# A change to a kernel

A Trainium2 kernel in raw Bass. Each change is traced through the code before it is run; then its result is given, and at the end why.

## The inputs

From the reference program:

~~~python
kernel_name = 'mk_conv_attn_hybrid_d2_conv_nchw128_12ba79'
~~~

The reference program's inputs, by name, type and shape:

~~~text
x: float32 [4, 128, 64, 64]
L0_conv_norm_w: float32 [128]
L0_conv_norm_b: float32 [128]
L0_conv_Wq: float32 [128, 128]
L0_conv_bq: float32 [128]
L0_conv_Wk: float32 [128, 128]
L0_conv_bk: float32 [128]
L0_conv_Wv: float32 [128, 128]
L0_conv_bv: float32 [128]
L0_conv_Wo: float32 [128, 128]
L0_conv_bo: float32 [128]
L1_attn_Wq: float32 [128, 128]
L1_attn_bq: float32 [128]
L1_attn_Wk: float32 [128, 128]
L1_attn_bk: float32 [128]
L1_attn_Wv: float32 [128, 128]
L1_attn_bv: float32 [128]
L1_ffn_router_w: float32 [128, 8]
L1_ffn_router_b: float32 [8]
L1_ffn_expert_w: float32 [8, 128, 128]
L1_ffn_expert_b: float32 [8, 128]
~~~

## The kernel

This version passes the check below. Parts that the changes do not touch are left out, as marked.

~~~python
import concourse.bass as bass
from concourse import mybir
from contextlib import ExitStack
def conv_attn_hybrid_kernel(nc, x, norm_w, norm_b, wq, bq, wk, bk, wv, bv_rows, wo, bo,
                            l1_wqT, l1_bq, l1_wkvT, l1_bkv_rows, router_w, router_b_rows,
                            expert_w, expert_b3, c_ident, c_center, c_mean, c_group, c_sel, c_lower,
                c_edges, out):
    fp32, bf16, fp16, i32 = mybir.dt.float32, mybir.dt.bfloat16, mybir.dt.float16, mybir.dt.int32
    ALU = mybir.AluOpType
    ACT = mybir.ActivationFunctionType
    AX = mybir.AxisListType
    B, C, N = x.shape
    P = 128
    T = 512
    NCH = N // T
    KT = N // P
    GROUP_CH = 4
    NP = KT // 2
    E = router_w.shape[1]
    GPARTS = 3
    NB = N // 256
    GN_EPS = LN_EPS = 1e-5
    XHAT_MAX = float(GROUP_CH * N) ** 0.5
    TOP = 32768.0
    RSQRT_SEED = float(0x5F3759DF)
    RSQRT_STEPS = 12
    LAG = 3
    SETUP_STEPS = 13
    PREP_STEPS = 20
    GATE_STEPS = 15
    ctx = ExitStack()
    with ctx:
        def sb(name, shape, dt=fp32):
            return ctx.enter_context(nc.sbuf_tensor(name, shape, dt))
        def pb(name, shape):
            return ctx.enter_context(nc.psum_tensor(name, shape, fp32))
        def sem(name):
            return ctx.enter_context(nc.semaphore(name))
        ident = sb("ident", [P, P])
# ... lines 40 to 70 left out
        cabs = sb("cabs", [P, 4])
        most = sb("most", [P, 1])
        bound = sb("bound", [P, 2])
        amr = sb("amr", [2, 1])
        amd = sb("amd", [2, 2])
        ag = sb("ag", [P, 2])
        pw = sb("pw", [P, 2])
        ipw = sb("ipw", [P, 2])
        sc = sb("sc", [P, 1])
        acc = sb("acc", [P, 2, T])
        mx = acc[:, 0, :]
        mq = sb("mq", [P, 4])
        dgm = sb("dgm", [P, 4, P])
        rs = sb("rs", [P, 2 * T])
        rl = sb("rl", [P, 4])
        dgl = sb("dgl", [P, 4, P])
        osb = sb("osb", [P, T])
        tt = sb("tt", [P, 2, T])
        xc = sb("xc", [P, T])
        sq = sb("sq", [P, T])
# ... lines 91 to 109 left out
        SB = 3
        psS = pb("psS", [P, SB, T])
# ... lines 112 to 114 left out
        ps1 = pb("ps1", [P, T])
        ps2 = pb("ps2", [P, T])
        consts_loaded, consts_made, x_loaded = sem("consts_loaded"), sem("consts_made"), sem("x_loaded")
        setup_step, abs_made, bounds_made, bounds_turned, bounds_shared = (
            sem(n) for n in ("setup_step", "abs_made", "bounds_made", "bounds_turned", "bounds_shared"))
        prep_step, group_summed, h_ready = sem("prep_step"), sem("group_summed"), sem("h_ready")
        q_made, k_made, v_made = sem("q_made"), sem("k_made"), sem("v_made")
        high_parts, low_parts, v_stored = sem("high_parts"), sem("low_parts"), sem("v_stored")
        scores_ready, scores_copied, max_taken, shifted = (
            sem(n) for n in ("scores_ready", "scores_copied", "max_taken", "shifted"))
        probs_ready, pv_done, rows_added = sem("probs_ready"), sem("pv_done"), sem("rows_added")
        max_folded, max_turned, query_max, max_diag, max_spread = (
            sem(n) for n in ("max_folded", "max_turned", "query_max", "max_diag", "max_spread"))
        sums_ready, sums_inverted, sums_diag, sums_spread = (
            sem(n) for n in ("sums_ready", "sums_inverted", "sums_diag", "sums_spread"))
        heads_copied, heads_normed, heads_mixed, layer0_out = (
            sem(n) for n in ("heads_copied", "heads_normed", "heads_mixed", "layer0_out"))
        centered, center_copied, squared, var_ready, rsqrt_step, ln_diag, ln_spread, normed = (
            [sem(f"{n}{k}") for k in range(2)] for n in
            ("centered", "center_copied", "squared", "var_ready", "rsqrt_step", "ln_diag", "ln_spread", "normed"))
        l1_q_made, l1_q_stored, l1_kv_made, l1_kv_stored, edges_masked, block_summed, window_added = (
            sem(n) for n in ("l1_q_made", "l1_q_stored", "l1_kv_made", "l1_kv_stored", "edges_masked",
# ... lines 137 to 143 left out
        n_const = [0]
        def walk(eng, prepare, first_scores, chunk, side):
            def image(b, n0, first):
                prepare(b, n0)
                first_scores(b, n0)
                if first:
                    for c in range(NCH - 2):
                        chunk(b, c, c, c % 2, 2)
                else:
                    chunk(b, 0, n0, 0, 2)
                    chunk(b, 1, n0 + 1, 1, 2)
                    with eng.Fori(1, NCH // 2 - 1) as twos:
                        c = twos * 2
                        chunk(b, c, n0 + c, 0, 2)
                        chunk(b, c + 1, n0 + c + 1, 1, 2)
                chunk(b, NCH - 2, n0 + NCH - 2, 0, 1)
                chunk(b, NCH - 1, n0 + NCH - 1, 1, 0)
            image(0, 0, True)
            with eng.Fori(1, B) as b:
                image(b, b * NCH, False)
            for n in range(B * NCH, B * NCH + LAG):
                for j in range(NP + 1):
                    side(n, n % NCH, n % 2, j)
        def has(n, lag):
            return not isinstance(n, int) or lag <= n < B * NCH + lag
        def tile_in_image(c, back):
            return (c - back) % NCH if isinstance(c, int) else c - back
        @block.sync
        def _(sp):
            def const(dst, src):
                sp.dma_start(dst, src).then_inc(consts_loaded, 16)
                n_const[0] += 16
            for i, v in enumerate((norm_w, norm_b, bq, bk, bo, l1_bq)):
                const(cols[:, i:i + 1], v)
            for dst, src in ((group, c_group), (wq_s, wq), (wk_s, wk), (wv_s, wv), (bv_s, bv_rows)):
                const(dst[:, :], src)
            def load_x(b, t):
                tile = slice(t * T, (t + 1) * T)
                sp.dma_start(xs[:, tile], x[bass.ds(b, 1), :, tile].rearrange("a c n -> (a c) n")).then_inc(x_loaded, 16)
            def next_x(b, t):
                sp.wait_ge(layer0_out, b * NCH + t + 1)
                load_x(b + 1, t)
            def store(m, b, j):
                sp.wait_ge(result_ready, m + 1)
                sp.dma_start(out[bass.ds(b, 1), :, j * T:(j + 1) * T].rearrange("a c n -> (a c) n"),
                             ob[:, :]).then_inc(stored, 16)
            for t in range(NCH):
                load_x(0, t)
            for dst, src in ((ident, c_ident), (center, c_center), (wo_s, wo), (lower, c_lower), (wq1_s, l1_wqT),
                             (wkv1_s, l1_wkvT), (bkv1_s, l1_bkv_rows), (rw_s, router_w), (rb_s, router_b_rows),
                             (eb_s, expert_b3), (meancol, c_mean)):
                const(dst[:, :], src)
            const(self32, c_sel)
            const(edges[:, :, :].rearrange("p a n -> p (a n)"), c_edges)
            const(ew_s[:, :, :], expert_w.rearrange("e d c -> d e c"))
            for t in range(NCH):
                next_x(0, t)
                if t >= LAG - 1:
                    store(t - LAG + 1, 0, t - LAG + 1)
            with sp.Fori(1, B - 1) as b:
                for t in range(NCH):
                    next_x(b, t)
                    m = t - LAG + 1
                    store(b * NCH + m, b if m >= 0 else b - 1, m % NCH)
            for m in range((B - 1) * NCH - LAG + 1, B * NCH):
                store(m, m // NCH, m % NCH)
            sp.wait_ge(stored, 16 * B * NCH)
        CONSTS = n_const[0]
        @block.gpsimd
        def _(pool):
            nc.gpsimd.memset(ones[:, :], 1.0).then_inc(consts_made, 1)
            def ln_diagonal(k, m):
                pool.wait_ge(rsqrt_step[k], RSQRT_STEPS * m + RSQRT_STEPS)
                if not (isinstance(m, int) and m == 0):
                    pool.wait_ge(ln_spread[k], m)
                nc.gpsimd.tensor_tensor(dgn[:, :, :], ident[:, :].unsqueeze(1).to_broadcast([P, 4, P]),
                                        rsm[k][:, 3, :].unsqueeze(2).to_broadcast([P, 4, P]),
                                        ALU.mult).then_inc(ln_diag[k], 1)
            def add_rows(n, j):
                pool.wait_ge(probs_ready, NP * n + j + 1)
                if j == 1:
                    if not (isinstance(n, int) and n == 0):
                        pool.wait_ge(sums_ready, n)
                    a = st[:, 0, :]
                else:
                    pool.wait_ge(rows_added, NP * n + j - 1)
                    a = rs[:, :]
                nc.gpsimd.tensor_tensor(rs[:, :], a, st[:, j, :], ALU.add).then_inc(rows_added, 1)
            def fold_rows(n):
                pool.wait_ge(rows_added, NP * n + NP - 1)
                nc.gpsimd.tensor_tensor(rs[:, 0:T], rs[:, 0:T], rs[:, T:2 * T], ALU.add).then_inc(rows_added, 1)
            def mask_edges(m):
                pool.wait_ge(l1_kv_stored, 2 * m + 2)
                for s in (0, 1):
                    last = nc.gpsimd.tensor_tensor(v3[:, :, 2 * s, :], v3[:, :, 1, :],
                                                   edges[:, s, :].unsqueeze(2).to_broadcast([P, 4, P]), ALU.mult)
                last.then_inc(edges_masked, 1)
            def side(n, c, par, j):
                if j == 3 and has(n, 1):
                    ln_diagonal(0, n - 1)
                if j == 8 and has(n, 1):
                    mask_edges(n - 1)
                if j == NP and has(n, 2):
                    ln_diagonal(1, n - 2)
            def chunk(b, c, n, par, ahead):
                for j in range(NP):
                    if j:
                        add_rows(n, j)
                    side(n, c, par, j)
                fold_rows(n)
                side(n, c, par, NP)
            pool.wait_ge(consts_loaded, CONSTS)
            walk(pool, lambda b, n0: None, lambda b, n0: None, chunk, side)
        @block.scalar
        def _(act):
            act.wait_ge(consts_loaded, CONSTS)
            nc.scalar.activation(sel[:, :, :].rearrange("p a n -> p (a n)"), self32, ACT.Copy).then_inc(consts_made, 1)
            nc.scalar.activation(identb[:, :], ident[:, :], ACT.Copy).then_inc(consts_made, 1)
            nc.scalar.activation(wabs[:, 0, :], wq_s[:, :], ACT.Abs).then_inc(abs_made, 1)
            nc.scalar.activation(wabs[:, 1, :], wk_s[:, :], ACT.Abs).then_inc(abs_made, 1)
            nc.scalar.activation(cabs[:, :], cols[:, 0:4], ACT.Abs).then_inc(abs_made, 1)
            act.wait_ge(setup_step, SETUP_STEPS)
            def prepare(b, n0):
                for t in range(NCH):
                    i = NCH * b + t
# ... lines 269 to 275 left out
            def copy_scores(n, k, first):
                act.wait_ge(scores_ready, KT * n + k + 1)
                if not first:
                    act.wait_ge(pv_done, NP * (n - 1) + k // 2 + 1)
                    act.wait_ge(rows_added, NP * (n - 1) + max(k // 2, 1))
                nc.scalar.activation(st[:, k // 2, (k % 2) * T:(k % 2 + 1) * T], psS[:, k % SB, :],
                                     ACT.Copy).then_inc(scores_copied, 1)
            def exponentiate(n, j):
                act.wait_ge(shifted, NP * n + j + 1)
                nc.scalar.activation(st[:, j, :], st[:, j, :], ACT.Exp, scale=sc[:, :]).then_inc(probs_ready, 1)
            def first_scores(b, n0):
                for k in range(KT):
                    copy_scores(n0, k, True)
            def ln_center(k, m):
                act.wait_ge(centered[k], m + 1)
                nc.scalar.activation(xc[:, :], ps0[:, :], ACT.Copy).then_inc(center_copied[k], 1)
                act.wait_ge(center_copied[k], m + 1)
                nc.scalar.activation(sq[:, :], xc[:, :], ACT.Square).then_inc(squared[k], 1)
            def l1_query(m, par):
                act.wait_ge(l1_q_made, m + 1)
                nc.scalar.activation(q1[:, par, :], ps0[:, :], ACT.Identity, bias=bq1_c).then_inc(l1_q_stored, 1)
            def scale_window(m, j, tiles_added):
                act.wait_ge(window_added, 4 * tiles_added)
                nc.scalar.activation(mcur[:, :, :].rearrange("p a n -> p (a n)"),
                                     mst[:, bass.ds((2 * j + 1) * P, 2 * P)], ACT.Copy,
                                     scale=float(C) ** -0.5).then_inc(window_scaled, 1)
            def exp_logits(m):
                act.wait_ge(gate_step, GATE_STEPS * m + 3)
                nc.scalar.activation(ex[:, :, :], em[:, :, :], ACT.Exp).then_inc(exps_made, 1)
            def store_gates(m):
                act.wait_ge(gates_turned, m + 1)
                nc.scalar.activation(gT[:, :], ps2[0:GPARTS * E, 0:T // 2].bitcast(bf16), ACT.Copy).then_inc(gates_stored, 1)
                act.wait_ge(gates_stored, 2 * m + 1)
                nc.scalar.activation(gTf, gT[:, :], ACT.Copy).then_inc(gates_stored, 1)
            def copy_heads(n):
                act.wait_ge(pv_done, NP * n + NP)
                nc.scalar.activation(osb[:, :], psO[:, :], ACT.Copy).then_inc(heads_copied, 1)
            def side(n, c, par, j):
                if has(n, 1):
                    if j == 1:
                        ln_center(0, n - 1)
                    if j == 5:
                        l1_query(n - 1, 1 - par)
                if has(n, 2):
                    if j == 12:
                        scale_window(n - 2, tile_in_image(c, 2), min(n, B * NCH) if isinstance(n, int) else n)
                    if j == 14:
                        ln_center(1, n - 2)
                if has(n, 3):
                    if j == 1:
                        exp_logits(n - 3)
                    if j == 4:
                        store_gates(n - 3)
            def chunk(b, c, n, par, ahead):
                for j in range(3):
                    exponentiate(n, j)
                for j in range(NP):
                    if ahead:
                        copy_scores(n + 1, 2 * j, False)
                        copy_scores(n + 1, 2 * j + 1, False)
                    side(n, c, par, j)
                    if j + 3 < NP:
                        exponentiate(n, j + 3)
                copy_heads(n)
            walk(act, prepare, first_scores, chunk, side)
        @block.vector
        def _(dve):
            v = nc.vector
            dve.wait_ge(consts_loaded, CONSTS)
            def rsqrt(var, s, step, base, k0):
                def link(ins):
                    ins.then_inc(step, 1)
                    link.k += 1
                    dve.wait_ge(step, base + link.k)
                link.k = k0
                link(v.tensor_scalar(s[1].bitcast(i32), s[0].bitcast(i32), 1, None, ALU.logical_shift_right))
                link(v.tensor_scalar(s[3].bitcast(i32), s[1].bitcast(i32), -1.0, RSQRT_SEED, ALU.mult, ALU.add))
                for _ in range(3):
                    link(v.tensor_tensor(s[1], s[3], s[3], ALU.mult))
                    link(v.scalar_tensor_tensor(s[2], s[1], -0.5, s[0], ALU.mult, ALU.mult))
                    link(v.scalar_tensor_tensor(s[3], s[2], 1.5, s[3], ALU.add, ALU.mult))
                return link.k
            def setup():
                k = 0
                def link(ins):
                    nonlocal k
                    ins.then_inc(setup_step, 1)
                    k += 1
                    dve.wait_ge(setup_step, k)
                dve.wait_ge(abs_made, 3)
                link(v.scalar_tensor_tensor(most[:, :], cabs[:, 0:1], XHAT_MAX, cabs[:, 1:2], ALU.mult, ALU.add))
                dve.wait_ge(bounds_made, 1)
                link(v.tensor_tensor(bound[:, :], ps0[:, 0:2], cabs[:, 2:4], ALU.add))
                dve.wait_ge(bounds_turned, 1)
                link(v.tensor_reduce(amr[:, :], ps0[0:2, 0:P], AX.X, ALU.max))
                link(v.tensor_scalar(amd[:, :], ident[0:2, 0:2], amr[:, :], None, ALU.mult))
                dve.wait_ge(bounds_shared, 1)
                link(v.tensor_scalar(ag[:, :], ps0[:, 0:2], 1e-15, 1.0 / TOP, ALU.max, ALU.mult))
                link(v.reciprocal(ipw[:, :], ag[:, :]))
                link(v.tensor_scalar(pw[:, :].bitcast(i32), ipw[:, :].bitcast(i32), 0x7F800000, None, ALU.bitwise_and))
                link(v.reciprocal(ipw[:, :], pw[:, :]))
                link(v.tensor_scalar(sc[:, :], ipw[:, 0:1], ipw[:, 1:2], float(C) ** -0.5, ALU.mult, ALU.mult))
                link(v.tensor_scalar(wq_s[:, :], wq_s[:, :], pw[:, 0:1], None, ALU.mult))
                link(v.tensor_scalar(wk_s[:, :], wk_s[:, :], pw[:, 1:2], None, ALU.mult))
                link(v.tensor_scalar(bq_c, bq_c, pw[:, 0:1], None, ALU.mult))
                link(v.tensor_scalar(bk_c, bk_c, pw[:, 1:2], None, ALU.mult))
                assert k == SETUP_STEPS, k
            setup()
            def prepare(b, n0):
                base = PREP_STEPS * b
                k = 0
                def link(ins):
                    nonlocal k
                    ins.then_inc(prep_step, 1)
                    k += 1
                    dve.wait_ge(prep_step, base + k)
                dve.wait_ge(x_loaded, 16 * NCH * (b + 1))
                for t in range(NCH):
                    last = v.bn_stats(bstats[:, t, :], xs[:, t * T:(t + 1) * T])
                if not isinstance(b, int):
                    dve.wait_ge(window_scaled, n0 - 2)
                link(last)
                v.memset(mst[:, 0:2 * P], 0.0).then_inc(prep_step, 1)
                k += 1
                link(v.bn_aggr(chst[:, :], bstats[:, :, :].rearrange("p a n -> p (a n)")))
                link(v.scalar_tensor_tensor(chst[:, 1:2], chst[:, 0:1], chst[:, 0:1], chst[:, 1:2], ALU.mult, ALU.add))
                dve.wait_ge(group_summed, b + 1)
                link(v.tensor_copy(gst[:, :], ps1[:, 0:2]))
                s = [gsm[:, i:i + 1] for i in range(8)]
                link(v.scalar_tensor_tensor(s[4], gst[:, 0:1], gst[:, 0:1], gst[:, 1:2], ALU.mult, ALU.subtract))
                link(v.tensor_scalar(s[0], s[4], -1.0, GN_EPS, ALU.mult, ALU.add))
                k = rsqrt(None, s, prep_step, base, k)
                link(v.tensor_tensor(s[5], s[3], gw_c, ALU.mult))
                link(v.scalar_tensor_tensor(s[6], gst[:, 0:1], s[5], gb_c, ALU.mult, ALU.subtract))
                if not isinstance(b, int):
                    dve.wait_ge(pv_done, NP * n0)
                    dve.wait_ge(rows_added, NP * n0)
                def normalise(t):
                    tile = slice(t * T, (t + 1) * T)
                    v.tensor_scalar(h[:, tile], xs[:, tile], s[5], s[6], ALU.mult, ALU.subtract).then_inc(h_ready, 1)
                assert k == PREP_STEPS, k
                normalise(0)
                normalise(1)
                for t in range(NCH):
# ... lines 420 to 424 left out
                    v.tensor_tensor(vs[:, 4 * t:4 * t + 4, :], (ps1, ps2)[t % 2][:, :].rearrange("p (a n) -> p a n", a=4),
                                    bv_s[:, :].unsqueeze(1).to_broadcast([P, 4, P]), ALU.add).then_inc(v_stored, 1)
                    dve.wait_ge(high_parts, 2 * i + 1)
                    v.scalar_tensor_tensor(kl[:, tile], (psS[:, 2, :], psM[:, :])[t % 2], bk_c, kh[:, tile], ALU.add,
                                           ALU.subtract).then_inc(low_parts, 1)
                    dve.wait_ge(high_parts, 2 * i + 2)
                    v.scalar_tensor_tensor(ql[:, tile], psS[:, t % 2, :], bq_c, qh[:, tile], ALU.add,
                                           ALU.subtract).then_inc(low_parts, 1)
            def take_max(n, k):
                dve.wait_ge(scores_copied, KT * n + k + 1)
                half = acc[:, k % 2, :]
                if k < 2:
                    v.tensor_copy(half, psS[:, k % SB, :]).then_inc(max_taken, 1)
                else:
                    dve.wait_ge(max_taken, KT * n + k - 1)
                    v.tensor_tensor(half, psS[:, k % SB, :], half, ALU.max).then_inc(max_taken, 1)
            def fold_max(n):
                dve.wait_ge(max_taken, KT * n + KT)
                v.tensor_tensor(mx, acc[:, 0, :], acc[:, 1, :], ALU.max).then_inc(max_folded, 1)
            def diagonal(dst, col):
                return v.tensor_tensor(dst[:, :, :], ident[:, :].unsqueeze(1).to_broadcast([P, 4, P]),
                                       col.unsqueeze(2).to_broadcast([P, 4, P]), ALU.mult)
            def query_maxima(n):
                dve.wait_ge(max_turned, n + 1)
                v.tensor_reduce(mq[:, :].unsqueeze(2), ps1[:, :].rearrange("p (a n) -> p a n", a=4), AX.X,
                                ALU.max).then_inc(query_max, 1)
                dve.wait_ge(query_max, n + 1)
                if not (isinstance(n, int) and n == 0):
                    dve.wait_ge(max_spread, n)
                diagonal(dgm, mq[:, :]).then_inc(max_diag, 1)
            def invert_sums(n):
                dve.wait_ge(sums_ready, n + 1)
                v.reciprocal(rl[:, :], ps2[:, 0:4]).then_inc(sums_inverted, 1)
                dve.wait_ge(sums_inverted, n + 1)
                if not (isinstance(n, int) and n == 0):
                    dve.wait_ge(sums_spread, n)
                diagonal(dgl, rl[:, :]).then_inc(sums_diag, 1)
            def norm_heads(n):
                dve.wait_ge(sums_spread, n + 1)
                dve.wait_ge(heads_copied, n + 1)
                v.tensor_tensor(osb[:, :], ps2[:, :], osb[:, :], ALU.mult).then_inc(heads_normed, 1)
            def residual(c, n, par):
                dve.wait_ge(heads_mixed, n + 1)
                v.scalar_tensor_tensor(tt[:, par, :], ps1[:, :], bo_c, xs[:, bass.ds(c * T, T)], ALU.add,
                                       ALU.add).then_inc(layer0_out, 1)
            def shift(n, j):
                if j == 0:
                    dve.wait_ge(max_spread, n + 1)
                pair = st[:, j, :].rearrange("p (a n) -> p a n", a=2)
                v.tensor_tensor(pair, pair, psM[:, :].unsqueeze(1).to_broadcast([P, 2, T]),
                                ALU.subtract).then_inc(shifted, 1)
            def first_scores(b, n0):
                for k in range(KT):
                    take_max(n0, k)
                fold_max(n0)
                query_maxima(n0)
            def ln_rsqrt(k, m):
                dve.wait_ge(var_ready[k], m + 1)
                s = [rsm[k][:, i, :] for i in range(4)]
                base = RSQRT_STEPS * m
                v.tensor_scalar(s[0], ps0[:, 0:4], LN_EPS, None, ALU.add).then_inc(rsqrt_step[k], 1)
                dve.wait_ge(rsqrt_step[k], base + 1)
                assert rsqrt(None, s, rsqrt_step[k], base, 1) == RSQRT_STEPS
            def ln_scale(k, m, dst):
                dve.wait_ge(ln_spread[k], m + 1)
                v.tensor_tensor(dst[:, :], ps0[:, :], xc[:, :], ALU.mult).then_inc(normed[k], 1)
            def l1_keys_values(m, i):
                dve.wait_ge(l1_kv_made, 2 * m + i + 1)
                kv = ps0[:, :].rearrange("p (a n) -> p a n", a=2)
                v.tensor_tensor(k3[:, 2 * i:2 * i + 2, :], kv[:, :, 0:P],
                                bkv1_s[:, 0:P].unsqueeze(1).to_broadcast([P, 2, P]), ALU.add)
                v.tensor_tensor(v3[:, 2 * i:2 * i + 2, 1, :], kv[:, :, P:2 * P],
                                bkv1_s[:, P:2 * P].unsqueeze(1).to_broadcast([P, 2, P]), ALU.add).then_inc(l1_kv_stored, 1)
            def add_windows(m, j, i):
                dve.wait_ge(block_summed, 2 * m + i + 1)
                if i:
                    dve.wait_ge(window_added, 4 * m + 2)
                slot = (2 * j + i) * P
                have = mst[:, bass.ds(slot, 2 * P)]
                v.tensor_tensor(have, ps0[:, 0:2 * P], have, ALU.add).then_inc(window_added, 1)
                v.tensor_copy(mst[:, bass.ds(slot + 2 * P, P)], ps0[:, 2 * P:3 * P]).then_inc(window_added, 1)
            def l1_residual(m, par):
                dve.wait_ge(attended, m + 1)
                if not (isinstance(m, int) and m == 0):
                    dve.wait_ge(result_ready, m)
                v.tensor_tensor(t1[:, :], ps0[:, :], tt[:, par, :], ALU.add).then_inc(t1_ready, 1)
            def gate_chain(m, k0):
                def link(ins):
                    ins.then_inc(gate_step, 1)
                    link.k += 1
                    dve.wait_ge(gate_step, GATE_STEPS * m + link.k)
# ... lines 516 to 548 left out
            def gate_input(m, e):
                dve.wait_ge(gate_spread, E * m + e + 1)
                if e >= 2:
                    dve.wait_ge(expert_done, E * m + e - 1)
                v.tensor_tensor(zg[:, e % 2, :], ps2[:, :], z[:, :], ALU.mult).then_inc(gated, 1)
            def result(m):
                dve.wait_ge(expert_done, E * m + E)
                if not (isinstance(m, int) and m == 0):
                    dve.wait_ge(stored, 16 * m)
                v.tensor_tensor(ob[:, :], ps1[:, :], t1[:, :], ALU.add).then_inc(result_ready, 1)
            def side(n, c, par, j):
                if has(n, 1):
                    if j == 2:
                        ln_rsqrt(0, n - 1)
                    if j == 4:
                        ln_scale(0, n - 1, y)
                    if j in (6, 7):
                        l1_keys_values(n - 1, j - 6)
                    if j in (9, 10):
                        add_windows(n - 1, tile_in_image(c, 1), j - 9)
                if has(n, 3):
                    if j == 0:
                        ln_scale(1, n - 3, z)
                    if j == 1:
                        gate_logits(n - 3)
                    if j == 2:
                        gate_weights(n - 3)
                    if 5 <= j < 5 + E:
                        gate_input(n - 3, j - 5)
                    if j == 13:
                        result(n - 3)
                if has(n, 2):
                    if j == 13:
                        l1_residual(n - 2, par)
                    if j == 15:
                        ln_rsqrt(1, n - 2)
            def chunk(b, c, n, par, ahead):
                for j in range(4):
                    shift(n, j)
                if not (isinstance(c, int) and c == 0):
                    residual(c - 1, n - 1, 1 - par)
                for j in range(NP):
                    if ahead:
                        take_max(n + 1, 2 * j)
                        take_max(n + 1, 2 * j + 1)
                    side(n, c, par, j)
                    if j + 4 < NP:
                        shift(n, j + 4)
                if ahead:
                    fold_max(n + 1)
                    query_maxima(n + 1)
                invert_sums(n)
                norm_heads(n)
                if not ahead:
                    residual(c, n, par)
            walk(dve, prepare, first_scores, chunk, side)
        @block.tensor
        def _(pe):
            mm = nc.tensor.matmul
            pe.wait_ge(consts_loaded, CONSTS)
            pe.wait_ge(consts_made, 3)
            pe.wait_ge(abs_made, 3)
            pe.wait_ge(setup_step, 1)
            for i in range(2):
                last = mm(ps0[:, i:i + 1], wabs[:, i, :], most[:, :], start=True, stop=True)
            last.then_inc(bounds_made, 1)
            pe.wait_ge(setup_step, 2)
            mm(ps0[0:2, 0:P], bound[:, :], ident[:, :], start=True, stop=True).then_inc(bounds_turned, 1)
            pe.wait_ge(setup_step, 4)
            mm(ps0[:, 0:2], ones[0:2, :], amd[:, :], start=True, stop=True).then_inc(bounds_shared, 1)
            pe.wait_ge(setup_step, SETUP_STEPS)
            def prepare(b, n0):
                pe.wait_ge(prep_step, PREP_STEPS * b + 4)
                mm(ps1[:, 0:2], group[:, :], chst[:, :], start=True, stop=True).then_inc(group_summed, 1)
                for t in range(NCH):
                    i = NCH * b + t
# ... lines 625 to 628 left out
                    for u in range(4):
                        last = mm((ps1, ps2)[t % 2][:, u * P:(u + 1) * P], h[:, t * T + u * P:t * T + (u + 1) * P],
                                  wv_s[:, :], start=True, stop=True)
                    last.then_inc(v_made, 1)
                    if t >= 2:
                        pe.wait_ge(low_parts, 2 * i - 2)
                    mm((psS[:, 2, :], psM[:, :])[t % 2], wk_s[:, :], h[:, tile], start=True, stop=True).then_inc(k_made, 1)
                    mm(psS[:, t % 2, :], wq_s[:, :], h[:, tile], start=True, stop=True).then_inc(q_made, 1)
            def scores(n, c, k, after_image=False):
                if k >= SB:
                    pe.wait_ge(max_taken, KT * n + k - SB + 1)
                elif not after_image:
                    pe.wait_ge(max_taken, KT * (n - 1) + KT - (KT - 1 - k) % SB)
                qs = bass.ds(c * T, T)
                key = slice(k * P, (k + 1) * P)
                dst = psS[:, k % SB, :]
                mm(dst, kh[:, key], qh[:, qs], start=True, stop=False)
                mm(dst, kh[:, key], ql[:, qs], start=False, stop=False)
                mm(dst, kl[:, key], qh[:, qs], start=False, stop=True).then_inc(scores_ready, 1)
            def values(n, j):
                pe.wait_ge(probs_ready, NP * n + j + 1)
                if j == 0 and not (isinstance(n, int) and n == 0):
                    pe.wait_ge(heads_copied, n)
                for u in range(2):
                    last = mm(psO[:, :], vs[:, 2 * j + u, :], st[:, j, u * T:(u + 1) * T],
                              start=(j == 0 and u == 0), stop=(j == NP - 1 and u == 1))
                last.then_inc(pv_done, 1)
            def turn_max(n):
                pe.wait_ge(max_folded, n + 1)
                for u in range(4):
                    last = nc.tensor.transpose(ps1[:, u * P:(u + 1) * P], mx[:, u * P:(u + 1) * P], ident[:, :])
                last.then_inc(max_turned, 1)
            def spread_max(n):
                pe.wait_ge(max_diag, n + 1)
                mm(psM[:, :], ones[:, :], dgm[:, :, :].rearrange("p a n -> p (a n)"), start=True,
                   stop=True).then_inc(max_spread, 1)
            def sum_rows(n):
                pe.wait_ge(rows_added, NP * n + NP)
                for u in range(4):
                    last = mm(ps2[:, u:u + 1], rs[:, u * P:(u + 1) * P], ones[:, 0:1], start=True, stop=True)
                last.then_inc(sums_ready, 1)
            def spread_sums(n):
                pe.wait_ge(sums_diag, n + 1)
                mm(ps2[:, :], ones[:, :], dgl[:, :, :].rearrange("p a n -> p (a n)"), start=True,
                   stop=True).then_inc(sums_spread, 1)
            def mix_heads(n):
                pe.wait_ge(heads_normed, n + 1)
                mm(ps1[:, :], wo_s[:, :], osb[:, :], start=True, stop=True).then_inc(heads_mixed, 1)
            def first_scores(b, n0):
                pe.wait_ge(low_parts, 2 * NCH * b + 2 * NCH)
                pe.wait_ge(v_stored, NCH * b + NCH)
                for k in range(KT):
                    scores(n0, 0, k, True)
                turn_max(n0)
                for k in range(SB):
                    scores(n0 + 1, 1, k)
                spread_max(n0)
            def ln_center(k, m, src, ready):
                pe.wait_ge(ready, m + 1)
                if k == 0 and not (isinstance(m, int) and m < 2):
                    pe.wait_ge(normed[1], m - 1)
                mm(ps0[:, :], center[:, :], src, start=True, stop=True).then_inc(centered[k], 1)
            def ln_variance(k, m):
                pe.wait_ge(squared[k], m + 1)
                for u in range(4):
                    last = mm(ps0[:, u:u + 1], sq[:, u * P:(u + 1) * P], meancol[:, :], start=True, stop=True)
                last.then_inc(var_ready[k], 1)
            def ln_spread_rsqrt(k, m):
                pe.wait_ge(ln_diag[k], m + 1)
                mm(ps0[:, :], ones[:, :], dgn[:, :, :].rearrange("p a n -> p (a n)"), start=True,
                   stop=True).then_inc(ln_spread[k], 1)
            def l1_queries(m):
                pe.wait_ge(normed[0], m + 1)
                mm(ps0[:, :], wq1_s[:, :], y[:, :], start=True, stop=True).then_inc(l1_q_made, 1)
            def l1_keys_values(m, i):
                pe.wait_ge(l1_q_stored, m + 1)
                if i:
                    pe.wait_ge(l1_kv_stored, 2 * m + 1)
                for u in range(2):
                    last = mm(ps0[:, 2 * u * P:2 * (u + 1) * P], y[:, (2 * i + u) * P:(2 * i + u + 1) * P],
                              wkv1_s[:, :], start=True, stop=True)
                last.then_inc(l1_kv_made, 1)
            def l1_block(m, i):
                pe.wait_ge(edges_masked, m + 1)
                if i:
                    pe.wait_ge(window_added, 4 * m + 2)
                for u in range(2):
                    last = mm(ps0[:, 0:3 * P], k3[:, 2 * i + u, :],
                              v3[:, 2 * i + u, :, :].rearrange("p a n -> p (a n)"), start=(u == 0), stop=(u == 1))
                last.then_inc(block_summed, 1)
            def l1_attend(m, par):
                pe.wait_ge(window_scaled, m + 1)
                pe.wait_ge(l1_q_stored, m + 1)
                for i in range(2):
                    last = mm(ps0[:, 2 * i * P:2 * (i + 1) * P], mcur[:, i, :], q1[:, par, 2 * i * P:2 * (i + 1) * P],
                              start=True, stop=True)
                last.then_inc(attended, 1)
            def router(m):
                pe.wait_ge(normed[1], m + 1)
                for u in range(4):
                    last = mm(ps2[:, u * E:(u + 1) * E], z[:, u * P:(u + 1) * P], rw_s[:, :], start=True, stop=True)
                last.then_inc(logits_made, 1)
            def turn_gates(m):
                pe.wait_ge(gate_step, GATE_STEPS * m + GATE_STEPS)
                dst = ps2[0:GPARTS * E, 0:T // 2].bitcast(bf16)
                for u in range(4):
                    last = nc.tensor.transpose(dst[:, u * P:(u + 1) * P], g24[:, u, :], identb[:, :])
                last.then_inc(gates_turned, 1)
            def expert_bias(m):
                pe.wait_ge(gates_stored, 2 * m + 2)
                mm(ps1[:, :], eb_s[:, :], gTf, start=True, stop=False)
            def spread_gate(m, e):
                if e:
                    pe.wait_ge(gated, E * m + e)
                mm(ps2[:, :], sel[:, e, :], gT[:, :], start=True, stop=True).then_inc(gate_spread, 1)
            def expert(m, e):
                pe.wait_ge(gated, E * m + e + 1)
                mm(ps1[:, :], ew_s[:, e, :], zg[:, e % 2, :], start=False, stop=(e == E - 1)).then_inc(expert_done, 1)
            def side(n, c, par, j):
                if has(n, 3):
                    if j == 0:
                        ln_spread_rsqrt(1, n - 3)
                    if j == 1:
                        router(n - 3)
                    if j == 4:
                        turn_gates(n - 3)
                    if j == 5:
                        expert_bias(n - 3)
                        spread_gate(n - 3, 0)
                    if 5 < j < 5 + E:
                        spread_gate(n - 3, j - 5)
                        expert(n - 3, j - 6)
                    if j == 5 + E:
                        expert(n - 3, E - 1)
                if has(n, 1):
                    if j == 1:
                        ln_center(0, n - 1, tt[:, 1 - par, :], layer0_out)
                    if j == 2:
                        ln_variance(0, n - 1)
                    if j == 4:
                        ln_spread_rsqrt(0, n - 1)
                    if j == 5:
                        l1_queries(n - 1)
                    if j in (6, 7):
                        l1_keys_values(n - 1, j - 6)
                    if j in (9, 10):
                        l1_block(n - 1, j - 9)
                if has(n, 2):
                    if j == 13:
                        l1_attend(n - 2, par)
                    if j == 14:
                        ln_center(1, n - 2, t1[:, :], t1_ready)
                    if j == 15:
                        ln_variance(1, n - 2)
            def chunk(b, c, n, par, ahead):
                side(n, c, par, 0)
                for j in range(NP):
                    values(n, j)
                    if j == 0 and not (isinstance(c, int) and c == 0):
                        mix_heads(n - 1)
                    if ahead:
                        for k in (2 * j, 2 * j + 1):
                            if k >= SB:
                                scores(n + 1, c + 1, k)
                    if j:
                        side(n, c, par, j)
                if ahead:
                    turn_max(n + 1)
                if ahead == 2:
                    for k in range(SB):
                        scores(n + 2, c + 2, k)
                sum_rows(n)
                if ahead:
                    spread_max(n + 1)
                spread_sums(n)
                if not ahead:
                    mix_heads(n)
            walk(pe, prepare, first_scores, chunk, side)
def kernel(**inputs):
    import numpy as np
    import concourse.bacc as bacc
    from concourse.bass_utils import run_bass_kernel_spmd
    def arr(name):
        return np.ascontiguousarray(inputs[name])
    def col(name):
        return arr(name).reshape(-1, 1)
    def rows(a, n=128):
        return np.ascontiguousarray(np.broadcast_to(a.reshape(1, -1), (n, a.size)))
    x = arr("x")
    b, c, hh, ww = x.shape
    e = inputs["L1_ffn_router_w"].shape[1]
    f = np.float32
    group = np.zeros((c, c), f)
    for g in range(0, c, 4):
        group[g:g + 4, g:g + 4] = 0.25
    center = np.full((c, c), -1.0 / c, f)
    center[np.arange(c), np.arange(c)] = 1.0 - 1.0 / c
    sel = np.zeros((3 * e, e * 128), f)
    lower = np.zeros((e, e), f)
    for i in range(e):
        for part in range(3):
            sel[part * e + i, i * 128:(i + 1) * 128] = 1.0
        lower[i, :i] = 1.0
    edges = np.ones((128, 2, 4), f)
    edges[127, 0, 1::2] = 0.0
    edges[0, 1, 0::2] = 0.0
    w1 = "L1_attn_W"
    arrays = {
        "x_in": x.reshape(b, c, hh * ww),
        "norm_w": col("L0_conv_norm_w"), "norm_b": col("L0_conv_norm_b"),
        "wq": arr("L0_conv_Wq"), "bq": col("L0_conv_bq"),
        "wk": arr("L0_conv_Wk"), "bk": col("L0_conv_bk"),
        "wv": arr("L0_conv_Wv"), "bv_rows": rows(arr("L0_conv_bv")),
        "wo": arr("L0_conv_Wo"), "bo": col("L0_conv_bo"),
        "l1_wqT": np.ascontiguousarray(arr(w1 + "q").T), "l1_bq": col("L1_attn_bq"),
        "l1_wkvT": np.ascontiguousarray(np.concatenate([arr(w1 + "k").T, arr(w1 + "v").T], axis=1)),
        "l1_bkv_rows": rows(np.concatenate([arr("L1_attn_bk"), arr("L1_attn_bv")])),
        "router_w": arr("L1_ffn_router_w"), "router_b_rows": rows(arr("L1_ffn_router_b")),
        "expert_w": arr("L1_ffn_expert_w"),
        "expert_b3": np.ascontiguousarray(np.tile(arr("L1_ffn_expert_b"), (3, 1))),
        "c_ident": np.eye(128, dtype=f), "c_center": center,
        "c_mean": np.full((128, 1), 1.0 / c, f), "c_group": group,
        "c_sel": sel, "c_lower": rows(lower), "c_edges": edges.reshape(128, 8),
    }
    nc = bacc.Bacc("TRN2", target_bir_lowering=False, num_devices=1)
    args = [nc.dram_tensor(n, a.shape, mybir.dt.float32, kind="ExternalInput").ap() for n, a in arrays.items()]
    args.append(nc.dram_tensor("out", (b, c, hh * ww), mybir.dt.float32, kind="ExternalOutput").ap())
    conv_attn_hybrid_kernel(nc, *args)
    r = run_bass_kernel_spmd(nc, [arrays], core_ids=[0])
    return r.results[0]["out"].reshape(b, c, hh, ww)
~~~

## The check

Each version is built for the chip and then run in the instruction-level simulator with its race detector on. The run must end, and the outputs must be finite and agree with the reference within bounds. A version can fail by a data race, a semaphore race, a deadlock, NaN or inf, wrong values, a read of memory that it has not written, or a refusal by the build. The simulator fills memory that was never written with NaN and refuses most reads of bytes that still belong to an earlier tile. The race detector takes semaphore waits and drains, with what follows from them, as order. Queue order serves between TensorE's matmuls and transposes, except in the row-tile case below; on another engine it does not order a compute instruction's write after an earlier compute instruction's read, whatever the distance. It also counts as data races, when nothing orders them, two engines on one PSUM bank and 32-partition quadrant, reads included; two matmuls from different row tiles of one tiling mode into one bank and quadrant; and two Pool instructions in which different Q7 cores both read or both write the same 16 partitions, the cores being counted from each operand's start partition. A wait on an engine's compute instruction covers its earlier compute instructions. Most reads of SBUF or PSUM bytes last written under another tensor's name are refused, padding included.

## Change 1, to the kernel above

~~~diff
--- before.py
+++ after.py
@@ -77,8 +77,7 @@
         pw = sb("pw", [P, 2])
         ipw = sb("ipw", [P, 2])
         sc = sb("sc", [P, 1])
-        acc = sb("acc", [P, 2, T])
-        mx = acc[:, 0, :]
+        acc = sb("acc", [P, T])
         mq = sb("mq", [P, 4])
         dgm = sb("dgm", [P, 4, P])
         rs = sb("rs", [P, 2 * T])
@@ -123,8 +122,8 @@
         scores_ready, scores_copied, max_taken, shifted = (
             sem(n) for n in ("scores_ready", "scores_copied", "max_taken", "shifted"))
         probs_ready, pv_done, rows_added = sem("probs_ready"), sem("pv_done"), sem("rows_added")
-        max_folded, max_turned, query_max, max_diag, max_spread = (
-            sem(n) for n in ("max_folded", "max_turned", "query_max", "max_diag", "max_spread"))
+        max_turned, query_max, max_diag, max_spread = (
+            sem(n) for n in ("max_turned", "query_max", "max_diag", "max_spread"))
         sums_ready, sums_inverted, sums_diag, sums_spread = (
             sem(n) for n in ("sums_ready", "sums_inverted", "sums_diag", "sums_spread"))
         heads_copied, heads_normed, heads_mixed, layer0_out = (
@@ -239,9 +238,9 @@
                                                    edges[:, s, :].unsqueeze(2).to_broadcast([P, 4, P]), ALU.mult)
                 last.then_inc(edges_masked, 1)
             def side(n, c, par, j):
-                if j == 3 and has(n, 1):
+                if j == 4 and has(n, 1):
                     ln_diagonal(0, n - 1)
-                if j == 8 and has(n, 1):
+                if j == 9 and has(n, 1):
                     mask_edges(n - 1)
                 if j == NP and has(n, 2):
                     ln_diagonal(1, n - 2)
@@ -312,9 +311,9 @@
                 nc.scalar.activation(osb[:, :], psO[:, :], ACT.Copy).then_inc(heads_copied, 1)
             def side(n, c, par, j):
                 if has(n, 1):
-                    if j == 1:
+                    if j == 2:
                         ln_center(0, n - 1)
-                    if j == 5:
+                    if j == 6:
                         l1_query(n - 1, 1 - par)
                 if has(n, 2):
                     if j == 12:
@@ -432,15 +431,11 @@
                                            ALU.subtract).then_inc(low_parts, 1)
             def take_max(n, k):
                 dve.wait_ge(scores_copied, KT * n + k + 1)
-                half = acc[:, k % 2, :]
-                if k < 2:
-                    v.tensor_copy(half, psS[:, k % SB, :]).then_inc(max_taken, 1)
+                if k == 0:
+                    v.tensor_copy(acc[:, :], psS[:, k % SB, :]).then_inc(max_taken, 1)
                 else:
-                    dve.wait_ge(max_taken, KT * n + k - 1)
-                    v.tensor_tensor(half, psS[:, k % SB, :], half, ALU.max).then_inc(max_taken, 1)
-            def fold_max(n):
-                dve.wait_ge(max_taken, KT * n + KT)
-                v.tensor_tensor(mx, acc[:, 0, :], acc[:, 1, :], ALU.max).then_inc(max_folded, 1)
+                    dve.wait_ge(max_taken, KT * n + k)
+                    v.tensor_tensor(acc[:, :], psS[:, k % SB, :], acc[:, :], ALU.max).then_inc(max_taken, 1)
             def diagonal(dst, col):
                 return v.tensor_tensor(dst[:, :, :], ident[:, :].unsqueeze(1).to_broadcast([P, 4, P]),
                                        col.unsqueeze(2).to_broadcast([P, 4, P]), ALU.mult)
@@ -476,7 +471,6 @@
             def first_scores(b, n0):
                 for k in range(KT):
                     take_max(n0, k)
-                fold_max(n0)
                 query_maxima(n0)
             def ln_rsqrt(k, m):
                 dve.wait_ge(var_ready[k], m + 1)
@@ -558,14 +552,14 @@
                 v.tensor_tensor(ob[:, :], ps1[:, :], t1[:, :], ALU.add).then_inc(result_ready, 1)
             def side(n, c, par, j):
                 if has(n, 1):
-                    if j == 2:
+                    if j == 3:
                         ln_rsqrt(0, n - 1)
-                    if j == 4:
+                    if j == 5:
                         ln_scale(0, n - 1, y)
-                    if j in (6, 7):
-                        l1_keys_values(n - 1, j - 6)
-                    if j in (9, 10):
-                        add_windows(n - 1, tile_in_image(c, 1), j - 9)
+                    if j in (7, 8):
+                        l1_keys_values(n - 1, j - 7)
+                    if j in (10, 11):
+                        add_windows(n - 1, tile_in_image(c, 1), j - 10)
                 if has(n, 3):
                     if j == 0:
                         ln_scale(1, n - 3, z)
@@ -583,23 +577,32 @@
                     if j == 15:
                         ln_rsqrt(1, n - 2)
             def chunk(b, c, n, par, ahead):
-                for j in range(4):
-                    shift(n, j)
-                if not (isinstance(c, int) and c == 0):
-                    residual(c - 1, n - 1, 1 - par)
+                behind = not (isinstance(c, int) and c == 0)
+                shift(n, 0)
+                shift(n, 1)
+                if behind:
+                    invert_sums(n - 1)
+                shift(n, 2)
+                side(n, c, par, 0)
+                if behind:
+                    norm_heads(n - 1)
+                shift(n, 3)
                 for j in range(NP):
                     if ahead:
                         take_max(n + 1, 2 * j)
                         take_max(n + 1, 2 * j + 1)
-                    side(n, c, par, j)
+                    if behind and j == 1:
+                        residual(c - 1, n - 1, 1 - par)
+                    if 0 < j < NP - 1:
+                        side(n, c, par, j)
                     if j + 4 < NP:
                         shift(n, j + 4)
                 if ahead:
-                    fold_max(n + 1)
                     query_maxima(n + 1)
-                invert_sums(n)
-                norm_heads(n)
+                side(n, c, par, NP - 1)
                 if not ahead:
+                    invert_sums(n)
+                    norm_heads(n)
                     residual(c, n, par)
             walk(dve, prepare, first_scores, chunk, side)
         @block.tensor
@@ -654,9 +657,9 @@
                               start=(j == 0 and u == 0), stop=(j == NP - 1 and u == 1))
                 last.then_inc(pv_done, 1)
             def turn_max(n):
-                pe.wait_ge(max_folded, n + 1)
+                pe.wait_ge(max_taken, KT * n + KT)
                 for u in range(4):
-                    last = nc.tensor.transpose(ps1[:, u * P:(u + 1) * P], mx[:, u * P:(u + 1) * P], ident[:, :])
+                    last = nc.tensor.transpose(ps1[:, u * P:(u + 1) * P], acc[:, u * P:(u + 1) * P], ident[:, :])
                 last.then_inc(max_turned, 1)
             def spread_max(n):
                 pe.wait_ge(max_diag, n + 1)
@@ -725,6 +728,7 @@
                 last.then_inc(attended, 1)
             def router(m):
                 pe.wait_ge(normed[1], m + 1)
+                pe.wait_ge(heads_normed, m + LAG)
                 for u in range(4):
                     last = mm(ps2[:, u * E:(u + 1) * E], z[:, u * P:(u + 1) * P], rw_s[:, :], start=True, stop=True)
                 last.then_inc(logits_made, 1)
@@ -761,18 +765,18 @@
                     if j == 5 + E:
                         expert(n - 3, E - 1)
                 if has(n, 1):
-                    if j == 1:
+                    if j == 2:
                         ln_center(0, n - 1, tt[:, 1 - par, :], layer0_out)
-                    if j == 2:
+                    if j == 3:
                         ln_variance(0, n - 1)
-                    if j == 4:
+                    if j == 5:
                         ln_spread_rsqrt(0, n - 1)
-                    if j == 5:
+                    if j == 6:
                         l1_queries(n - 1)
-                    if j in (6, 7):
-                        l1_keys_values(n - 1, j - 6)
-                    if j in (9, 10):
-                        l1_block(n - 1, j - 9)
+                    if j in (7, 8):
+                        l1_keys_values(n - 1, j - 7)
+                    if j in (10, 11):
+                        l1_block(n - 1, j - 10)
                 if has(n, 2):
                     if j == 13:
                         l1_attend(n - 2, par)
@@ -781,10 +785,13 @@
                     if j == 15:
                         ln_variance(1, n - 2)
             def chunk(b, c, n, par, ahead):
+                behind = not (isinstance(c, int) and c == 0)
                 side(n, c, par, 0)
                 for j in range(NP):
                     values(n, j)
-                    if j == 0 and not (isinstance(c, int) and c == 0):
+                    if behind and j == 0:
+                        spread_sums(n - 1)
+                    if behind and j == 1:
                         mix_heads(n - 1)
                     if ahead:
                         for k in (2 * j, 2 * j + 1):
@@ -797,11 +804,11 @@
                 if ahead == 2:
                     for k in range(SB):
                         scores(n + 2, c + 2, k)
-                sum_rows(n)
                 if ahead:
                     spread_max(n + 1)
-                spread_sums(n)
+                sum_rows(n)
                 if not ahead:
+                    spread_sums(n)
                     mix_heads(n)
             walk(pe, prepare, first_scores, chunk, side)
 def kernel(**inputs):
~~~

### Trace

1. Hunks in order.
 - `acc` shrinks from [P, 2, T] to [P, T]; `mx` goes.
 - Semaphore `max_folded` goes.
 - Pool `side`: `ln_diagonal(0)` moves to j=4, `mask_edges` to 9.
 - Activation `side`: `ln_center(0)` moves to 2, `l1_query` to 6.
 - `take_max`: one chain over `acc`; `fold_max` goes, also from `first_scores`.
 - Vector `side`: layer-1 steps move one j later.
 - Vector `chunk`: `invert_sums(n-1)` and `norm_heads(n-1)` move into the next chunk's head; `side(...,0)` comes earlier, `residual` goes to j=1, `side(...,NP-1)` follows `query_maxima`.
 - `turn_max` waits on `max_taken` and reads `acc`.
 - `router` gains `pe.wait_ge(heads_normed, m + LAG)`.
 - Tensor `side`: the same shift of one j.
 - Tensor `chunk`: `spread_sums(n-1)` at j=0, `mix_heads(n-1)` at j=1, `sum_rows` after `spread_max`.

2. The maximum chain. For k=0 `tensor_copy` writes `acc`; k≥1 first waits `max_taken >= KT*n + k`, so k=1 waits for one increment, k=2 for two, k=KT-1 for KT-1. Each read of `acc` follows the completed write. Can k=0 of tile n+1 overwrite `acc` while the tensor engine transposes tile n? `query_maxima(n)` is earlier on the vector queue and waits `max_turned >= n + 1`. That closes it. `turn_max` waits `KT*n + KT`, the final link. No remaining printed line names `mx`, `max_folded` or `fold_max`.

3. Bank `ps1`. Its users are `turn_max`, `mix_heads`, and the expert group. `mix_heads(n-1)` at j=1 overwrites the transposed maxima of n; `spread_max(n)`, earlier on the tensor queue, waited `max_diag`, which follows `query_max`. `expert_bias` at j=5 overwrites what `residual(n-1)` reads; `ln_center(0, n-1)` at j=2 waits `layer0_out >= n`. `turn_max(n+1)` overwrites what `result(n-3)` reads at j=13; the last `take_max(n+1, ...)` at j=15 is later on the vector engine, and a wait on it covers earlier ones. With ahead=0, `mix_heads(n)` waits `heads_normed`, also later than `result`. Ordered.

4. Bank `ps2`. `sum_rows(n-1)` writes four columns, `invert_sums(n-1)` reads them in chunk n after `sums_ready`, `spread_sums(n-1)` writes the bank after `sums_diag`, `norm_heads(n-1)` reads after `sums_spread`. The next writer is `router(n-3)` at j=1, and with m=n-3 its new wait asks `heads_normed >= n`, exactly the read of n-1. Later `sum_rows(n)` follows `expert(n-3, E-1)`, which waited on the last `gated`. During chunks the bank is ordered; the inner reads of `gate_logits` and `gate_weights` are left out and not guessed at.

5. `osb` and `psO`. Can `copy_heads(n)` overwrite `osb` before `mix_heads(n-1)` has read it? `copy_heads(n)` waits `pv_done >= NP*n + NP`, from `values(n, 15)`, issued after `mix_heads(n-1)` at j=1; the TensorE page of the Trainium skill says matmuls start and complete in program order. `values(n,0)` still waits `heads_copied >= n`. Closed.

6. Bank `ps0` and layer 1. `ln_scale(1, n-3)` reads `ps0` and `xc` at side 0; `ln_center(0, n-1)` at j=2 waits `normed[1] >= n-2`, which covers it. Key/value tiles run at 7 and 8, the mask at 9 after `l1_kv_stored`, blocks at 10 and 11 with `edges_masked` and `window_added` waits. `scale_window` at 12 waits `4*n` window increments; `add_windows(n-1, 1)` at j=11 supplies them, before `l1_attend` at 13. Ordered.

7. Does the new interleaving stall inside a chunk? Vector: shift 0, 1, `invert_sums(n-1)`, shift 2, side 0, `norm_heads(n-1)`. Tensor: `sum_rows(n-1)` ends chunk n-1, then side 0, `values(n,0)`, `spread_sums(n-1)`. `values(n,0)` needs only exponentials of shift 0. `norm_heads` needs `sums_spread`, which needs `sums_diag` from `invert_sums`, already issued. At j=1 the tensor engine issues `mix_heads` before score k=3, so `take_max(n+1,3)` and then `residual` can proceed. Pool's j=4 diagonal precedes tensor j=5. Steady chunks progress.

8. Counting `heads_normed`. Only `norm_heads` increments it in the printed code, once per call. In an image, chunk 0 is not behind; chunks 1..NCH-1 norm tiles 0..NCH-2; the last chunk, ahead=0, norms tile NCH-1 too. That is NCH per image and B*NCH overall. For c=0 of a later image, n=b*NCH, the router asks b*NCH, already reached at the end of the preceding image. Middle trips agree.

9. What does the router ask in the tail? `walk` ends with `for n in range(B * NCH, B * NCH + LAG)`, calling only `side`. `has(n, 3)` admits `3 <= n < B*NCH + 3`, so all three tail trips call `router(n-3)` at j=1.
 - n=B*NCH: m=B*NCH-3, wait for B*NCH: met.
 - n=B*NCH+1: m=B*NCH-2, wait for B*NCH+1.
 - n=B*NCH+2: m=B*NCH-1, wait for B*NCH+2.
 The tail issues no `norm_heads`, so the count stays at B*NCH and the second trip's wait is never met.

10. Can anything release it? m is a plain integer here and the wait has no guard. The tensor engine stops before its router matmuls; `logits_made` never advances for that tile, so its experts never run, `expert_done` falls short, `result` cannot issue, and `sp.wait_ge(result_ready, m + 1)` holds the sync queue.

11. Weighing. The bank, `acc`, `osb` and layer-1 orders traced above hold on every printed line, so no race is expected earlier in the run. The router's new wait in the second tail trip is certain on every schedule: it asks one more `heads_normed` than exists. The forecast is a hang near the end, after all image chunks have finished.

Verdict before the run: it deadlocks (chance of passing: 3 in 100).

### Result

The version deadlocked.

~~~text
DeadlockException: Deadlock detected!
simulate(): machine quiescent with 57 timeline(s) still parked — deadlock:
  core 0 I-1350: parked on SemWait { wait: SyncWait { sync_type: semaphore, id: 145, ant_name: Some("rsqrt_step1"), wait_mode: sem_ge_imm, wait_value: Some(384), wait_reg: None }, receive_overhead_ns: 8 }
  core 0 I-14360: parked on SemWait { wait: SyncWait { sync_type: semaphore, id: 133, ant_name: Some("heads_normed"), wait_mode: sem_ge_imm, wait_value: Some(33), wait_reg: None }, receive_overhead_ns: 29 }
  core 0 I-259: parked on SemWait { wait: SyncWait { sync_type: semaphore, id: 170, ant_name: Some("result_ready"), wait_mode: sem_ge_imm, wait_value: Some(31), wait_reg: None }, receive_overhead_ns: 0 }
[cut]
~~~

## Trying a fix

Step 9 found it: `heads_normed` parked at 33 is `m + LAG` for m=30, one above the 32 implied by `rsqrt_step1` 384 = 12*32. `result_ready` 31 is the store of tile 30, held as step 10 says. The message is cut after three lines.

~~~diff
--- before.py
+++ after.py
@@ -729,5 +729,5 @@
             def router(m):
                 pe.wait_ge(normed[1], m + 1)
-                pe.wait_ge(heads_normed, m + LAG)
+                pe.wait_ge(heads_normed, min(m + LAG, B * NCH) if isinstance(m, int) else m + LAG)
                 for u in range(4):
                     last = mm(ps2[:, u * E:(u + 1) * E], z[:, u * P:(u + 1) * P], rw_s[:, :], start=True, stop=True)
~~~

The tail trips now ask 32, 32 and 32, a count reached when the last image ends; every earlier wait is unchanged, so the ordering of `ps2` stays. No increment, buffer or instruction is added. `mix_heads` of the last tile precedes the tail's routers and already waits for `heads_normed >= B*NCH`, so the cap removes no needed order. What remains is a fault in the tail or left-out gate lines that the hang hid. Chance of passing: 90 in 100.

The patched version passed the check.

The run confirms that the cap cures the hang and that no second fault hid behind it in the simulator; the patched version was not run on a chip. The patch adds no order and gives up no overlap or part of the change. The capped wait repeats what `mix_heads` already waits for on the tensor queue, so dropping the line is another possible cure, which no run tested. `scale_window` already carries the same kind of cap.

## Why change 1 failed

The rule that decides the case comes from the code: a wait for at least a count above the total of its increments cannot end. The page on debugging hangs in the Trainium skill lists unsatisfiable waits as a cause, so a chip would hang too (not run).

Before the change `router` had no such wait. `mix_heads` for the preceding tile stood earlier on the tensor queue and waited for `heads_normed`, which already put the last read of `ps2` before the router's write.

The trace in hindsight. The forecast was right. Step 9 decided it, on the count from step 8, and step 10's chain to the sync queue holds.

Step 7 has one false phrase: "`values(n,0)` needs only exponentials of shift 0". It also has `pe.wait_ge(heads_copied, n)`, which step 5 itself cites; `copy_heads(n-1)` stands earlier on the scalar queue, so the finding holds.

Step 3's list of the users of `ps1` is incomplete: `prepare` also writes it, with the group sums and the value products. Its first write waits on `prep_step`, which the vector engine raises after the preceding image's last `residual`, so that finding holds too.

Step 4 set aside the left-out `gate_logits` and `gate_weights`. The patched version raised no race there in the simulator.

To carry over. When a wait with a lagged count is added to a step that also runs in drain trips after the main loop, compare its value in each of those trips with the total number of increments the producer makes.
